# First half of layer 2: the hand-over of the projected node rows from VectorE to ScalarE, the settle counts of that loop, and a tidy-up of the signal list

A Trainium2 kernel in raw Bass, reviewed for correctness before it was run.

## The reference

~~~python
import numpy as np
import jax
import jax.numpy as jnp
def _softmax(x, axis=-1):
    return jax.nn.softmax(x, axis=axis)
def _gelu(x):
    return jax.nn.gelu(x, approximate=True)
def _silu(x):
    return jax.nn.silu(x)
def _sigmoid(x):
    return jax.nn.sigmoid(x)
def _layernorm(x, axis=-1, eps=1e-05):
    m = jnp.mean(x, axis=axis, keepdims=True)
    v = jnp.var(x, axis=axis, keepdims=True)
    return (x - m) / jnp.sqrt(v + eps)
def _scatter_add(tgt, idx, src, axis=0):
    return tgt.at[idx].add(src)
def _segment_sum(src, seg, n):
    return jax.ops.segment_sum(src, seg, n)
kernel_name = 'mk_gnn_preln_d4_gnn_r64_dad785'
def setup_inputs(seed: int=0):
    np.random.seed(seed)
    _w = jnp.asarray
    def _rec_inputs():
        import jax
        import jax.numpy as jnp
        _gk = jax.random.key(seed)
        x = -0.0005121 + 1.001 * jax.random.normal(jax.random.fold_in(_gk, 1), (100000, 32), jnp.float32)
        src = jax.random.randint(jax.random.fold_in(_gk, 2), (50000,), 0, 100000, jnp.int32)
        dst = jnp.minimum((100000 * jax.random.uniform(jax.random.fold_in(_gk, 3), (50000,)) ** 2.0).astype(jnp.int32), 99999)
        _o = jnp.argsort(dst, stable=True)
        src = src[_o]
        dst = dst[_o]
        edge_attr3_2x32 = -8.16379e-05 + 0.999858 * jax.random.normal(jax.random.fold_in(_gk, 12), (50000, 2, 32), jnp.float32)
        return (x, src, dst, edge_attr3_2x32)
    x, src, dst, edge_attr3_2x32 = _rec_inputs()
    def _L0_gnn_setup():
        import jax, jax.numpy as jnp
        import numpy as np
        import math
        N_NODES = 100000
        N_EDGES = 25000
        IN_DIM = 32
        OUT_DIM = 32
        key = jax.random.key(seed)
        k1, k2, k3, k4 = jax.random.split(key, 4)
        X = jax.random.normal(k1, (N_NODES, IN_DIM), dtype=jnp.float32)
        src_idx = jax.random.randint(k2, (N_EDGES,), 0, N_NODES, dtype=jnp.int64)
        dst_idx = jax.random.randint(k3, (N_EDGES,), 0, N_NODES, dtype=jnp.int64)
        stdv = 1.0 / math.sqrt(OUT_DIM)
        W = jax.random.uniform(k4, (IN_DIM, OUT_DIM), dtype=jnp.float32, minval=-stdv, maxval=stdv)
        return {'X': X, 'W': W, 'src_idx': src_idx, 'dst_idx': dst_idx}
    _L0_gnn_all = _L0_gnn_setup()
    _L0_gnn_in = {k: v for k, v in _L0_gnn_all.items() if k in ('W',)}
    del _L0_gnn_all
    def _L1_gnn_setup():
        import jax, jax.numpy as jnp
        import numpy as np
        N = 50000
        E = 25000
        H = 2
        F = 32
        IN = 32
        OUT = 32
        NEG_SLOPE = 0.2
        key = jax.random.key(seed)
        ks = jax.random.split(key, 11)
        s = 0.1
        return {'feat': jax.random.normal(ks[0], (N, IN), jnp.float32), 'r_feat': jax.random.normal(ks[1], (E, H, F), jnp.float32), 'src': jax.random.randint(ks[2], (E,), 0, N), 'dst': jax.random.randint(ks[3], (E,), 0, N), 'W1': jax.random.normal(ks[4], (IN, OUT), jnp.float32) * s, 'b1': jnp.zeros((OUT,), jnp.float32), 'W2s': jax.random.normal(ks[5], (IN, H * F), jnp.float32) * s, 'b2s': jnp.zeros((H * F,), jnp.float32), 'W2d': jax.random.normal(ks[6], (IN, H * F), jnp.float32) * s, 'b2d': jnp.zeros((H * F,), jnp.float32), 'attn': jax.random.normal(ks[7], (1, H, F), jnp.float32) * s}
    _L1_gnn_all = _L1_gnn_setup()
    _L1_gnn_in = {k: v for k, v in _L1_gnn_all.items() if k in ('W1', 'b1', 'W2s', 'b2s', 'W2d', 'b2d', 'attn')}
    del _L1_gnn_all
    def _L2_gnn_setup():
        import jax, jax.numpy as jnp
        import numpy as np
        N = 100000
        E = 25000
        IN_C, HID, OUT_C = (32, 64, 32)
        def _mean_aggregate(x, src, dst, num_nodes):
            summed = jax.ops.segment_sum(x[src], dst, num_segments=num_nodes)
            deg = jax.ops.segment_sum(jnp.ones((src.shape[0],), x.dtype), dst, num_segments=num_nodes)
            return summed / jnp.maximum(deg, 1.0)[:, None]
        def _sage_conv(x, src, dst, W_l, b, W_r):
            agg = _mean_aggregate(x, src, dst, x.shape[0])
            return agg @ W_l + b + x @ W_r
        key = jax.random.key(seed)
        ks = jax.random.split(key, 8)
        x = jax.random.normal(ks[0], (N, IN_C), dtype=jnp.float32)
        edge_index = jax.random.randint(ks[1], (2, E), 0, N, dtype=jnp.int64)
        s1 = 1.0 / np.sqrt(IN_C)
        s2 = 1.0 / np.sqrt(HID)
        W1_l = jax.random.uniform(ks[2], (IN_C, HID), jnp.float32, -s1, s1)
        b1 = jnp.zeros((HID,), jnp.float32)
        W1_r = jax.random.uniform(ks[3], (IN_C, HID), jnp.float32, -s1, s1)
        W2_l = jax.random.uniform(ks[4], (HID, OUT_C), jnp.float32, -s2, s2)
        b2 = jnp.zeros((OUT_C,), jnp.float32)
        W2_r = jax.random.uniform(ks[5], (HID, OUT_C), jnp.float32, -s2, s2)
        return {'x': x, 'edge_index': edge_index, 'W1_l': W1_l, 'b1': b1, 'W1_r': W1_r, 'W2_l': W2_l, 'b2': b2, 'W2_r': W2_r}
    _L2_gnn_all = _L2_gnn_setup()
    _L2_gnn_in = {k: v for k, v in _L2_gnn_all.items() if k in ('W1_l', 'b1', 'W1_r', 'W2_l', 'b2', 'W2_r')}
    del _L2_gnn_all
    def _L3_gnn_setup():
        import jax, jax.numpy as jnp
        import numpy as np
        N_NODES = 100000
        N_EDGES = 25000
        IN_FEATS = 32
        OUT_FEATS = 32
        key = jax.random.key(seed)
        k1, k2, k3, k4, k5 = jax.random.split(key, 5)
        feature = jax.random.normal(k1, (N_NODES, IN_FEATS), dtype=jnp.float32)
        src = jax.random.randint(k2, (N_EDGES,), 0, N_NODES, dtype=jnp.int64)
        dst = jax.random.randint(k3, (N_EDGES,), 0, N_NODES, dtype=jnp.int64)
        dst = jnp.where(dst == src, (dst + 1) % N_NODES, dst)
        W = jax.random.normal(k4, (OUT_FEATS, IN_FEATS), dtype=jnp.float32) / np.sqrt(IN_FEATS)
        bias = jnp.zeros((OUT_FEATS,), dtype=jnp.float32)
        return {'feature': feature, 'src': src, 'dst': dst, 'W': W, 'bias': bias}
    _L3_gnn_all = _L3_gnn_setup()
    _L3_gnn_in = {k: v for k, v in _L3_gnn_all.items() if k in ('W', 'bias')}
    del _L3_gnn_all
    return {'x': x, 'src': src, 'dst': dst, 'edge_attr3_2x32': edge_attr3_2x32, 'L0_gnn_W': _L0_gnn_in['W'], 'L1_gnn_W1': _L1_gnn_in['W1'], 'L1_gnn_b1': _L1_gnn_in['b1'], 'L1_gnn_W2s': _L1_gnn_in['W2s'], 'L1_gnn_b2s': _L1_gnn_in['b2s'], 'L1_gnn_W2d': _L1_gnn_in['W2d'], 'L1_gnn_b2d': _L1_gnn_in['b2d'], 'L1_gnn_attn': _L1_gnn_in['attn'], 'L2_gnn_W1_l': _L2_gnn_in['W1_l'], 'L2_gnn_b1': _L2_gnn_in['b1'], 'L2_gnn_W1_r': _L2_gnn_in['W1_r'], 'L2_gnn_W2_l': _L2_gnn_in['W2_l'], 'L2_gnn_b2': _L2_gnn_in['b2'], 'L2_gnn_W2_r': _L2_gnn_in['W2_r'], 'L3_gnn_W': _L3_gnn_in['W'], 'L3_gnn_bias': _L3_gnn_in['bias']}
def reference(x, src, dst, edge_attr3_2x32, L0_gnn_W, L1_gnn_W1, L1_gnn_b1, L1_gnn_W2s, L1_gnn_b2s, L1_gnn_W2d, L1_gnn_b2d, L1_gnn_attn, L2_gnn_W1_l, L2_gnn_b1, L2_gnn_W1_r, L2_gnn_W2_l, L2_gnn_b2, L2_gnn_W2_r, L3_gnn_W, L3_gnn_bias):
    import jax
    import jax.numpy as jnp
    def _L0_gnn_ref(X, W, src_idx, dst_idx):
        import jax, jax.numpy as jnp
        import numpy as np
        import math
        N_NODES = 100000
        N_EDGES = 25000
        IN_DIM = 32
        OUT_DIM = 32
        agg = jax.ops.segment_sum(X[src_idx], dst_idx, num_segments=N_NODES)
        return agg @ W
    def _L1_gnn_ref(feat, r_feat, src, dst, W1, b1, W2s, b2s, W2d, b2d, attn):
        import jax, jax.numpy as jnp
        import numpy as np
        N = 50000
        E = 25000
        H = 2
        F = 32
        IN = 32
        OUT = 32
        NEG_SLOPE = 0.2
        n = feat.shape[0]
        feat_src = (feat @ W2s + b2s).reshape(n, H, F)
        feat_dst = (feat @ W2d + b2d).reshape(n, H, F)
        en = feat_src[src]
        ev = feat_dst[dst]
        e = jax.nn.leaky_relu(en + ev, negative_slope=NEG_SLOPE)
        e = jnp.sum(e * attn, axis=-1, keepdims=True)
        m = jax.ops.segment_max(e, dst, num_segments=n)
        m = jnp.where(jnp.isfinite(m), m, 0.0)
        ee = jnp.exp(e - m[dst])
        denom = jax.ops.segment_sum(ee, dst, num_segments=n)
        alpha = ee / jnp.maximum(denom[dst], 1e-09)
        msg = jax.nn.softmax(en * r_feat * alpha, axis=-1)
        g_agg = jax.ops.segment_sum(msg, dst, num_segments=n)
        g_sum = jnp.sum(g_agg, axis=1)
        rst = (feat + g_sum) @ W1 + b1
        return rst
    def _L2_gnn_ref(x, edge_index, W1_l, b1, W1_r, W2_l, b2, W2_r):
        import jax, jax.numpy as jnp
        import numpy as np
        N = 100000
        E = 25000
        IN_C, HID, OUT_C = (32, 64, 32)
        def _mean_aggregate(x, src, dst, num_nodes):
            summed = jax.ops.segment_sum(x[src], dst, num_segments=num_nodes)
            deg = jax.ops.segment_sum(jnp.ones((src.shape[0],), x.dtype), dst, num_segments=num_nodes)
            return summed / jnp.maximum(deg, 1.0)[:, None]
        def _sage_conv(x, src, dst, W_l, b, W_r):
            agg = _mean_aggregate(x, src, dst, x.shape[0])
            return agg @ W_l + b + x @ W_r
        src, dst = (edge_index[0], edge_index[1])
        h = jax.nn.relu(_sage_conv(x, src, dst, W1_l, b1, W1_r))
        return _sage_conv(h, src, dst, W2_l, b2, W2_r)
    def _L3_gnn_ref(feature, src, dst, W, bias):
        import jax, jax.numpy as jnp
        import numpy as np
        N_NODES = 100000
        N_EDGES = 25000
        IN_FEATS = 32
        OUT_FEATS = 32
        n = feature.shape[0]
        loops = jnp.arange(n, dtype=src.dtype)
        src_all = jnp.concatenate([src, loops])
        dst_all = jnp.concatenate([dst, loops])
        deg = jax.ops.segment_sum(jnp.ones_like(dst_all, dtype=feature.dtype), dst_all, num_segments=n)
        deg = jnp.maximum(deg, 1.0)[:, None]
        inv_sqrt_deg = jax.lax.rsqrt(deg)
        h = jnp.einsum('ni,oi->no', feature * inv_sqrt_deg, W)
        agg = jax.ops.segment_sum(h[src_all], dst_all, num_segments=n)
        out = jax.nn.relu(agg * inv_sqrt_deg + bias)
        return out
    edge_index = jnp.stack([src, dst])
    h = jnp.maximum(_layernorm(x, axis=-1), 0.0)
    x = x + _L0_gnn_ref(h, L0_gnn_W, src, dst)
    h = jnp.maximum(_layernorm(x, axis=-1), 0.0)
    x = x + _L1_gnn_ref(h, edge_attr3_2x32, src, dst, L1_gnn_W1, L1_gnn_b1, L1_gnn_W2s, L1_gnn_b2s, L1_gnn_W2d, L1_gnn_b2d, L1_gnn_attn)
    h = jnp.maximum(_layernorm(x, axis=-1), 0.0)
    x = x + _L2_gnn_ref(h, edge_index, L2_gnn_W1_l, L2_gnn_b1, L2_gnn_W1_r, L2_gnn_W2_l, L2_gnn_b2, L2_gnn_W2_r)
    h = jnp.maximum(_layernorm(x, axis=-1), 0.0)
    x = x + _L3_gnn_ref(h, src, dst, L3_gnn_W, L3_gnn_bias)
    return x
_drawn_inputs = setup_inputs
def setup_inputs(seed=0):
    import zlib
    import numpy as np
    out = dict(_drawn_inputs(seed))
    spreads = {'L1_gnn_b1': (0.0, 0.1),
     'L1_gnn_b2s': (0.0, 0.8),
     'L1_gnn_b2d': (0.0, 0.8),
     'L2_gnn_b1': (0.0, 0.1),
     'L2_gnn_b2': (0.0, 0.1),
     'L3_gnn_bias': (0.0, 0.1)}
    factors = {'edge_attr3_2x32': 8.0, 'L1_gnn_W2s': 8.0, 'L1_gnn_W2d': 8.0, 'L1_gnn_attn': 8.0}
    for name, (base, spread) in spreads.items():
        noise = np.random.default_rng([zlib.crc32(name.encode()), seed]).standard_normal(out[name].shape)
        drawn = base * np.exp(spread * noise) if base else spread * noise
        out[name] = jnp.asarray(drawn.astype(out[name].dtype))
    for name, factor in factors.items():
        out[name] = (out[name] * factor).astype(out[name].dtype)
    return out
~~~

## The kernel before

This version passed the check below.

Parts that the change does not touch are left out, as marked.

~~~python
import numpy as np
from contextlib import ExitStack
import concourse.bass as bass
from concourse import mybir
F32 = mybir.dt.float32
BF16 = mybir.dt.bfloat16
F16 = mybir.dt.float16
I32 = mybir.dt.int32
U32 = mybir.dt.uint32
ALU = mybir.AluOpType
ACT = mybir.ActivationFunctionType
AX = mybir.AxisListType.X
P = 128
F = 32
GROUPS = 4
HALVES = 2
Q = GROUPS * HALVES
SPAN = HALVES * P
CHUNK = GROUPS * SPAN
LINE = 512
NODE_COLS = 16
RING = 2
SLOTS = 4
FAR = 1.0e30
EPS = 1e-5
SLOPE = 0.2
# ... lines 27 to 61 left out
class Order:
# ... lines 63 to 76 left out
    def close(self, turns=1):
        self.before += self.k * turns
    def enter_turn(self, eng, turn, per_turn):
        self.eng, self.k = eng, 0
        self.base = self.before if turn.i is None else self.before + (turn.i * turn.unroll + turn.n) * per_turn
    def leave_turn(self, turn, per_turn):
        if turn.i is None:
            self.before += self.k
# ... lines 85 to 150 left out
def build(nc, d, NC):
# ... lines 152 to 154 left out
    with ExitStack() as ctx:
        def sb(name, shape, dt=F32):
            return ctx.enter_context(nc.sbuf_tensor(name, shape, dt))
        k.bank = [ctx.enter_context(nc.psum_tensor(f"bank{n}", [P, 512], F32)) for n in range(8)]
# ... lines 159 to 202 left out
        k.line_f = sb("line_f", [k.SP, LINE])
        k.line_b = sb("line_b", [k.SP, LINE])
        k.line_diag = sb("line_diag", [k.SP, k.SP])
        k.logits = sb("logits", [P, 8, NC * 2])
        k.alpha = sb("alpha", [P, NC, 2 * Q])
        def sem(name):
            return ctx.enter_context(nc.semaphore(name))
        k.dve, k.act, k.pool = Order(sem("dve_done")), Order(sem("act_done")), Order(sem("pool_done"))
        def signal(name, unit=1):
            return Signal(sem(name), unit)
        k.loaded = signal("loaded", 16)
        k.prepared = signal("prepared")
        k.dst_set = signal("dst_set")
        k.line_carried = signal("line_carried")
        k.line_scanned = signal("line_scanned")
        k.turned = signal("turned")
        k.turned_used = signal("turned_used")
        k.gathered = [signal(f"gathered{n}", 16 * Q) for n in range(SLOTS)]
        k.index_set = signal("index_set")
        k.gather_started = signal("gather_started")
        k.ring_free = [signal(f"ring_free{n}") for n in range(SLOTS)]
        k.rows_ready = signal("rows_ready")
        k.columns_ready = signal("columns_ready")
        k.scanned_alone = signal("scanned_alone")
        k.carried = signal("carried")
        k.scanned = signal("scanned")
        k.projected = signal("projected")
        k.projected_used = signal("projected_used")
        k.e_ln, k.n_ln = NormSignals(signal, "e"), NormSignals(signal, "n")
        k.e_out = signal("e_out")
        k.e_stored = [signal(f"e_stored{n}", 16) for n in range(RING)]
        k.e_loaded = [signal(f"e_loaded{n}", 16) for n in range(RING)]
        k.e_load_used = signal("e_load_used")
        k.n_loaded = [signal(f"n_loaded{n}", 16) for n in range(RING)]
        k.n_load_used = signal("n_load_used")
        k.h_loaded = [signal(f"h_loaded{n}", 16) for n in range(RING)]
        k.x_loaded = [signal(f"x_loaded{n}", 16) for n in range(SLOTS)]
        k.x_stored = [signal(f"x_stored{n}", 16) for n in range(RING)]
        k.n_out = signal("n_out")
        k.n_out2 = signal("n_out2")
        k.n_stored = [signal(f"n_stored{n}", 16) for n in range(RING)]
        k.n_rows = signal("n_rows")
        k.n_columns = signal("n_columns")
        k.n_columns_kept = signal("n_columns_kept")
        k.n_hidden = signal("n_hidden")
        k.n_hidden_kept = signal("n_hidden_kept")
        k.n_projected = signal("n_projected")
        k.e_columns = signal("e_columns")
        k.e_columns_kept = signal("e_columns_kept")
        k.e_hidden = signal("e_hidden")
        k.e_hidden_kept = signal("e_hidden_kept")
        k.e_projected = signal("e_projected")
        k.e_gap = signal("e_gap")
        k.e_en = signal("e_en")
        k.e_state = signal("e_state")
        k.e_logits = signal("e_logits")
        k.e_logits_kept = signal("e_logits_kept")
        k.weighted = signal("weighted")
        k.raised = signal("raised")
        k.summed = signal("summed")
        k.counted = signal("counted")
        k.onehot = signal("onehot")
        k.scattered = [signal(f"scattered{n}", 16 * Q) for n in range(SLOTS)]
        k.sort_dve = Order(sem("sort_dve_done"))
        k.sort = SortSemaphores(sem)
        k.dst_sorted = nc.dram_tensor("dst_sorted", (k.EP + 2,), I32).ap()
        k.src_sorted = nc.dram_tensor("src_sorted", (k.EP,), I32).ap()
        k.attr_sorted = nc.dram_tensor("attr_sorted", (k.EP, 2 * F), F32).ap()
        k.t01 = nc.dram_tensor("table01", (k.NP + k.EP, F + 1), F32).ap()
        k.t2 = nc.dram_tensor("table2", (k.NP + k.EP, F), F32).ap()
        k.t2b = nc.dram_tensor("table2b", (k.NP + k.EP, F), F32).ap()
        k.t3 = nc.dram_tensor("table3", (k.NP + k.EP, F), F32).ap()
        k.xa = nc.dram_tensor("nodes_after1", (k.NP, F), F32).ap()
        k.xb = nc.dram_tensor("nodes_after2", (k.NP, F), F32).ap()
        k.gap_rows = nc.dram_tensor("edge_gaps", (k.EP, 2 * F), F32).ap()
# ... lines 278 to 280 left out
        with ExitStack() as inner:
            ring = inner.enter_context(nc.sbuf_tensor("dest_ring", [P, SLOTS, Q, F], F32))
            index_ring = inner.enter_context(nc.sbuf_tensor("dest_index_ring", [P, SLOTS, Q], U32))
            prepare_edges(k, ring, index_ring)
            gather_destinations(k, ring, index_ring)
        with ExitStack() as inner:
            k.sums0 = inner.enter_context(nc.sbuf_tensor("sums0", [P, NC * SPAN], F32))
# ... lines 288 to 294 left out
def allocator(k, ctx, phase):
    def sb(name, shape, dt=F32):
        return ctx.enter_context(k.nc.sbuf_tensor(f"{phase}_{name}", shape, dt))
# ... lines 298 to 331 left out
FORWARD, FORWARD_BEFORE, BACKWARD, BACKWARD_AFTER = range(4)
# ... lines 333 to 716 left out
def gather_destinations(k, ring, index_ring):
    nc, d, NC, JN = k.nc, k.d, k.NC, k.JN
    half = JN // 2
    with ExitStack() as ctx:
# ... lines 721 to 741 left out
        LATEST, EARLIER = 1, 4
        kept_alone = max(NC - (NC + LATEST) // 2 + EARLIER, SLOTS)
        counts = [k.bank[0][:, 0:half], k.bank[1][:, 0:half]]
        with nc.Block() as block:
# ... lines 746 to 773 left out
            def _(dve):
# ... lines 775 to 817 left out
                for turn in skewed(dve, NC, LATEST):
# ... lines 819 to 822 left out
                    for c in turn.late(1):
                        dve.wait_ge(*k.n_stored[c.place].at(c.uses + 1))
                        dve.tensor_copy(table[:, c.place, :, F].bitcast(I32), pos[:, bass.ds(c.n * NODE_COLS, NODE_COLS)])
                        ln_scale(dve, k, k.n_ln, c.n, NODE_COLS, t[c.place], table[:, c.place, :, 0:F]
                                 ).then_inc(k.n_out.sem, 1)
                    for c in turn.late(0):
                        ln_variance(dve, k, k.n_ln, c.n, t[c.place])
# ... lines 830 to 849 left out
            def _(sp):
# ... lines 851 to 860 left out
                for turn in skewed(sp, NC, LATEST):
# ... lines 862 to 865 left out
                    for c in turn.late(1):
                        sp.wait_ge(*k.n_out.at(c.n + 1))
                        sp.dma_start(node_rows(k.t01, c.n, k.NP), table[:, c.place, :, :].rearrange("p n f -> p (n f)")
                                     ).then_inc(k.n_stored[c.place].sem, 16)
# ... lines 870 to 881 left out
def layer0(k):
    nc, d, NC = k.nc, k.d, k.NC
    with ExitStack() as ctx:
# ... lines 885 to 900 left out
        LATEST = 3
        with nc.Block() as block:
# ... lines 903 to 936 left out
            def _(pe):
                for turn in skewed(pe, NC, LATEST):
# ... lines 939 to 944 left out
                    for c in turn.late(1):
# ... lines 946 to 948 left out
                        for part in range(4):
                            at = slice(part * P, (part + 1) * P)
                            pe.matmul(n_projected[:, at], n_kept[:, c.place, at], k.w1[:], start=True, stop=False)
                            last = pe.matmul(n_projected[:, at], k.ones_row[:], k.b1_row[:], start=False, stop=True)
                        last.then_inc(k.n_projected.sem, 1)
                    for c in turn.late(0):
                        pe_carry(pe, k, s, c.n, s.last(c.place), carry)
# ... lines 956 to 961 left out
            def _(dve):
# ... lines 963 to 968 left out
                for turn in skewed(dve, NC, LATEST):
                    order.enter_turn(dve, turn, 6)
                    for c in turn.late(2):
                        dve.wait_ge(*k.n_loaded[c.place].at(c.uses + 1))
                        dve.wait_ge(*k.n_projected.at(c.n + 1))
                        order.settle(dve.tensor_tensor(n_x[:, c.place, :], n_x[:, c.place, :], n_projected[:], ALU.add))
                        ln_centre(dve, k, k.n_ln, n_x[:, c.place, :].rearrange("p (n f) -> p n f", f=F), NODE_COLS,
                                  tn[c.place])
                        dve.wait_ge(*k.e_stored[c.place].at(c.uses + 1))
                        ln_scale(dve, k, k.e_ln, c.n, Q, te[c.place], out[:, c.place, :, 0:F]).then_inc(k.e_out.sem, 1)
                    for c in turn.late(1):
                        dve.wait_ge(*k.projected.at(c.n + 1))
# ... lines 981 to 985 left out
                    for c in turn.late(3):
                        dve.wait_ge(*k.n_stored[c.place].at(c.uses + 1))
                        ln_scale(dve, k, k.n_ln, c.n, NODE_COLS, tn[c.place], n_out[:, c.place, :, :]).then_inc(k.n_out.sem, 1)
                    for c in turn.late(0):
                        dve_scan(dve, k, c.n, columns, carry, s.sums[:, c.place, :])
# ... lines 991 to 996 left out
            def _(sp):
# ... lines 998 to 1007 left out
                for turn in skewed(sp, NC, LATEST):
# ... lines 1009 to 1012 left out
                    for c in turn.late(2):
                        sp.wait_ge(*k.n_ln.centred.at(c.n + 1))
                        sp.dma_start(node_rows(k.xa, c.n, k.NP), n_x[:, c.place, :]).then_inc(k.x_stored[c.place].sem, 16)
                        sp.wait_ge(*k.e_out.at(c.n + 1))
                        sp.dma_start(edge_rows(k.t01, k.NP, c.n), out[:, c.place, :, :].rearrange("p q f -> p (q f)")
                                     ).then_inc(k.e_stored[c.place].sem, 16)
                    for c in turn.late(3):
                        if c.ahead:
                            sp.wait_ge(*k.x_stored[c.place].at(c.uses + 1))
                            fetch_x(c.n + RING, c.place)
                        sp.wait_ge(*k.n_out.at(c.n + 1))
                        sp.dma_start(node_rows(k.t2, c.n, k.NP), n_out[:, c.place, :, :].rearrange("p n f -> p (n f)")
                                     ).then_inc(k.n_stored[c.place].sem, 16)
# ... lines 1026 to 1051 left out
def layer1_logits(k):
    nc, d, NC = k.nc, k.d, k.NC
    with ExitStack() as ctx:
# ... lines 1055 to 1071 left out
        REV = NC - 1
        LATEST = 4
        with nc.Block() as block:
# ... lines 1075 to 1081 left out
            def _(act):
                start_ring(act, k, k.table_index, index_ring, REV)
                for turn in skewed(act, NC, LATEST, SLOTS):
# ... lines 1085 to 1102 left out
                    for m in turn.late(3):
                        act.wait_ge(*k.e_hidden.at(m.n + 1))
                        act.activation(hidden[:, m.place, 0, :], z[:], ACT.Identity, bias=k.bz[:, 0:1])
                        act.activation(hidden[:, m.place, 1, :], z[:], ACT.Relu, bias=k.bz[:, 0:1]
                                       ).then_inc(k.e_hidden_kept.sem, 1)
                    for m in turn.late(1):
                        act.wait_ge(*k.e_ln.centred.at(m.n + 1))
# ... lines 1110 to 1116 left out
            def _(pe):
                for turn in skewed(pe, NC, LATEST):
                    for m in turn.late(4):
                        pe.wait_ge(*k.e_hidden_kept.at(m.n + 1))
                        if not m.first:
                            pe.wait_ge(*k.e_logits_kept.at(m.n))
# ... lines 1123 to 1132 left out
                    for m in turn.late(3):
                        pe.wait_ge(*k.e_columns_kept.at(m.n + 1))
                        for j in range(2):
# ... lines 1136 to 1138 left out
                            last = pe.matmul(z[:, at], k.w2d[:, j * P:(j + 1) * P], kept[:, m.place, 0:SPAN],
                                             start=False, stop=True)
                        last.then_inc(k.e_hidden.sem, 1)
                        if not m.first:
                            pe.wait_ge(*k.e_gap.at(m.n))
# ... lines 1144 to 1158 left out
                    for m in turn.late(2):
                        pe.wait_ge(*k.rows_ready.at(m.n + 1))
                        pe_turn(pe, k, rows, both[:, SPAN:2 * SPAN])
                        pe.wait_ge(*k.e_out.at(m.n + 1))
                        pe_turn(pe, k, h1[:, m.place, :, :].rearrange("p q f -> p (q f)"), both[:, 0:SPAN]
                                ).then_inc(k.e_columns.sem, 1)
            @block.vector
            def _(dve):
# ... lines 1167 to 1170 left out
                for turn in skewed(dve, NC, LATEST):
                    order.enter_turn(dve, turn, 8)
                    for m in turn.late(2):
                        ln_scale(dve, k, k.e_ln, m.n, Q, t[m.place], h1[:, m.place, :, :]).then_inc(k.e_out.sem, 1)
                    for m in turn.late(4):
                        dve.wait_ge(*k.e_loaded[m.place].at(m.uses + 1))
# ... lines 1177 to 1309 left out
def layer1_sums(k):
    nc, NC = k.nc, k.NC
    with ExitStack() as ctx:
# ... lines 1313 to 1328 left out
        LATEST = 5
        with nc.Block() as block:
# ... lines 1331 to 1388 left out
            def _(dve):
# ... lines 1390 to 1393 left out
                for turn in skewed(dve, NC, LATEST):
# ... lines 1395 to 1408 left out
                    for c in turn.late(5):
                        dve.wait_ge(*k.e_ln.rooted.at(c.n + 1))
                        dve.wait_ge(*k.e_stored[c.place].at(c.uses + 1))
                        dve.scalar_tensor_tensor(out[:, c.place, :, :], t[c.place].centred, 0.0,
                                                 spread(t[c.place].inv, Q, F), ALU.max, ALU.mult).then_inc(k.e_out.sem, 1)
                    for c in turn.late(4):
                        dve.wait_ge(*k.e_ln.squared.at(c.n + 1))
# ... lines 1416 to 1420 left out
            def _(sp):
# ... lines 1422 to 1427 left out
                for turn in skewed(sp, NC, LATEST):
# ... lines 1429 to 1432 left out
                    for c in turn.late(5):
                        sp.wait_ge(*k.e_out.at(c.n + 1))
                        sp.dma_start(edge_rows(k.t2, k.NP, c.n), out[:, c.place, :, :].rearrange("p q f -> p (q f)")
                                     ).then_inc(k.e_stored[c.place].sem, 16)
# ... lines 1437 to 1452 left out
def layer2_first(k):
    nc, d, NC = k.nc, k.d, k.NC
    with ExitStack() as ctx:
# ... lines 1456 to 1468 left out
        n_hidden = sb("n_hidden", [P, RING, 2, 4 * P])
        n_out = sb("n_out", [P, RING, NODE_COLS, F])
        columns, carry = k.bank[0][:, 0:SPAN], k.bank[0][:, SPAN:SPAN + 1]
        turned, e_hidden, e_rows = k.bank[1][:, 0:SPAN], k.bank[2], k.bank[3]
        n_columns, n_hid, n_rows = k.bank[4], (k.bank[5], k.bank[6]), (k.bank[7], k.bank[6])
        LATEST = 2
        with nc.Block() as block:
            @block.gpsimd
            def _(pool):
                for c, slot, i in chunks(pool, NC, ring=SLOTS):
                    pool.wait_ge(*k.index_set.at(c + 1))
                    pool.wait_ge(*k.ring_free[slot].at(i + 1))
                    gather(pool, k, k.t2, ring, index_ring, slot)
            @block.scalar
            def _(act):
                start_ring(act, k, k.table_index, index_ring)
                for turn in skewed(act, NC, LATEST, SLOTS):
                    for c in turn.late(2):
                        act.wait_ge(*k.n_hidden.at(c.n + 1))
                        for j in range(2):
                            last = act.activation(n_hidden[:, c.place, j, :], n_hid[j][:], ACT.Relu, bias=k.b1_col)
                        last.then_inc(k.n_hidden_kept.sem, 1)
                    for c in turn.late(1):
                        act.wait_ge(*k.e_hidden.at(c.n + 1))
                        act.activation(hidden[:, c.place, :, :].rearrange("p j n -> p (j n)"), e_hidden[:], ACT.Relu,
                                       bias=k.b1_col).then_inc(k.e_hidden_kept.sem, 1)
                    for c in turn.late(0):
                        act_next_index(act, k, k.table_index, index_ring, c)
                        act.wait_ge(*k.rows_ready.at(c.n + 1))
                        act.sem_inc(k.ring_free[c.slot].sem, 1)
                    for c in turn.late(2):
                        act.wait_ge(*k.e_state.at(c.n + 1))
                        act.wait_ge(*k.e_stored[c.place].at(c.uses + 1))
                        act.activation(out[:, c.place, :, :], e_rows[:].rearrange("p (n f) -> p n f", f=2 * F)[:, :, 0:F],
                                       ACT.Copy).then_inc(k.e_out.sem, 1)
                        act.wait_ge(*k.n_out.at(c.n + 1))
                        act.wait_ge(*k.n_stored[c.place].at(c.uses + 1))
                        for part in range(2):
                            last = act.activation(n_out[:, c.place, 8 * part:8 * part + 8, :],
                                                  n_rows[part][:].rearrange("p (n f) -> p n f", f=2 * F)[:, :, 0:F], ACT.Copy)
                        last.then_inc(k.n_out2.sem, 1)
                    for c in turn.late(0):
                        act.wait_ge(*k.e_columns.at(c.n + 1))
                        act.activation(kept[:, c.place, :], turned, ACT.Copy).then_inc(k.e_columns_kept.sem, 1)
                        act.wait_ge(*k.n_columns.at(c.n + 1))
                        act.activation(n_kept[:, c.place, :], n_columns[:], ACT.Copy).then_inc(k.n_columns_kept.sem, 1)
            @block.tensor
            def _(pe):
                for turn in skewed(pe, NC, LATEST):
                    for c in turn.late(2):
                        pe.wait_ge(*k.e_hidden_kept.at(c.n + 1))
                        if not c.first:
                            pe.wait_ge(*k.e_out.at(c.n))
                        for h in range(HALVES):
                            for j in range(2):
                                last = pe.matmul(e_rows[:, (2 * h + j) * P:(2 * h + j + 1) * P],
                                                 hidden[:, c.place, j, h * P:(h + 1) * P], k.w2lr[:], start=True, stop=True)
                        last.then_inc(k.e_projected.sem, 1)
                    for c in turn.late(1):
                        pe.wait_ge(*k.e_columns_kept.at(c.n + 1))
                        pe.wait_ge(*k.scanned.at(c.n + 1))
                        for j in range(2):
                            at = slice(j * SPAN, (j + 1) * SPAN)
                            pe.matmul(e_hidden[:, at], k.w1l[:, j * P:(j + 1) * P], s.sums[:, c.place, :], start=True, stop=False)
                            last = pe.matmul(e_hidden[:, at], k.w1r[:, j * P:(j + 1) * P], kept[:, c.place, :],
                                             start=False, stop=True)
                        last.then_inc(k.e_hidden.sem, 1)
                    for c in turn.late(0):
                        pe.wait_ge(*k.rows_ready.at(c.n + 1))
                        pe_turn(pe, k, rows, columns).then_inc(k.columns_ready.sem, 1)
                    for c in turn.late(2):
                        pe.wait_ge(*k.n_hidden_kept.at(c.n + 1))
                        for part in range(4):
                            for j in range(2):
                                last = pe.matmul(n_rows[part // 2][:, (part % 2 * 2 + j) * P:(part % 2 * 2 + j + 1) * P],
                                                 n_hidden[:, c.place, j, part * P:(part + 1) * P], k.w2lr[:],
                                                 start=True, stop=True)
                        last.then_inc(k.n_projected.sem, 1)
                    for c in turn.late(0):
                        pe_carry(pe, k, s, c.n, s.last(c.place), carry)
                        pe.wait_ge(*k.e_loaded[c.place].at(c.uses + 1))
                        pe_turn(pe, k, h2[:, c.place, :], turned).then_inc(k.e_columns.sem, 1)
                        pe.wait_ge(*k.h_loaded[c.place].at(c.uses + 1))
                        if not c.first:
                            pe.wait_ge(*k.n_columns_kept.at(c.n))
                        for part in range(4):
                            last = pe.transpose(n_columns[:, part * P:(part + 1) * P],
                                                n_h2[:, c.place, part * P:(part + 1) * P], k.ident[:])
                        last.then_inc(k.n_columns.sem, 1)
                    for c in turn.late(1):
                        if not c.first:
                            pe.wait_ge(*k.n_out2.at(c.n))
                        pe.wait_ge(*k.n_columns_kept.at(c.n + 1))
                        for j in range(2):
                            last = pe.matmul(n_hid[j][:], k.w1r[:, j * P:(j + 1) * P], n_kept[:, c.place, :],
                                             start=True, stop=True)
                        last.then_inc(k.n_hidden.sem, 1)
            @block.vector
            def _(dve):
                order = k.dve
                order.enter(dve)
                order.settle(dve.memset(s.sums[:], 0.0))
                order.close()
                for turn in skewed(dve, NC, LATEST, SLOTS):
                    order.enter_turn(dve, turn, 2)
                    for c in turn.late(0):
                        dve_average(dve, k, c, ring, rows)
                    for c in turn.late(2):
                        dve.wait_ge(*k.e_projected.at(c.n + 1))
                        order.settle(dve.tensor_tensor(xnew[:], e_rows[:].rearrange("p (n f) -> p n f", f=2 * F)[:, :, F:2 * F],
                                                       k.b2[:].unsqueeze(1).to_broadcast([P, Q, F]), ALU.add))
                        state = flat(k.state[:, bass.ds(c.n, 1), :])
                        dve.tensor_tensor(state, state, xnew[:].rearrange("p q f -> p (q f)"), ALU.add
                                          ).then_inc(k.e_state.sem, 1)
                    for c in turn.late(0):
                        dve_scan_alone(dve, k, s, c.n, columns)
                    for c in turn.late(2):
                        dve.wait_ge(*k.n_loaded[c.place].at(c.uses + 1))
                        dve.wait_ge(*k.n_projected.at(c.n + 1))
                        for part in range(2):
                            at = n_x[:, c.place, 8 * part:8 * part + 8, :]
                            last = dve.tensor_tensor(at, at, n_rows[part][:].rearrange("p (n f) -> p n f", f=2 * F)[:, :, F:2 * F],
                                                     ALU.add)
                        order.settle(last)
                        dve.tensor_tensor(n_x[:, c.place, :, :], n_x[:, c.place, :, :],
                                          k.b2[:].unsqueeze(1).to_broadcast([P, NODE_COLS, F]), ALU.add).then_inc(k.n_out.sem, 1)
                    for c in turn.late(0):
                        dve_scan(dve, k, c.n, columns, carry, s.sums[:, c.place, :])
                    order.leave_turn(turn, 2)
            @block.sync
            def _(sp):
                def fetch_x(c, place):
                    sp.dma_start(n_x[:, place, :, :].rearrange("p n f -> p (n f)"), node_rows(k.xa, c, k.NP)
                                 ).then_inc(k.n_loaded[place].sem, 16)
                def fetch_h(c, place):
                    sp.dma_start(n_h2[:, place, :], node_rows(k.t2, c, k.NP)).then_inc(k.h_loaded[place].sem, 16)
                    sp.dma_start(h2[:, place, :], edge_rows(k.t2, k.NP, c)).then_inc(k.e_loaded[place].sem, 16)
                for place in range(RING):
                    sp.sem_inc(k.n_stored[place].sem, 16)
                    sp.sem_inc(k.e_stored[place].sem, 16)
                    fetch_h(place, place)
                    fetch_x(place, place)
                for turn in skewed(sp, NC, LATEST):
                    for c in turn.late(2):
                        sp.wait_ge(*k.e_out.at(c.n + 1))
                        sp.dma_start(edge_rows(k.t2b, k.NP, c.n), out[:, c.place, :, :].rearrange("p q f -> p (q f)")
                                     ).then_inc(k.e_stored[c.place].sem, 16)
                        sp.wait_ge(*k.n_out.at(c.n + 1))
                        sp.dma_start(node_rows(k.xb, c.n, k.NP), n_x[:, c.place, :, :].rearrange("p n f -> p (n f)")
                                     ).then_inc(k.x_stored[c.place].sem, 16)
                        sp.wait_ge(*k.n_out2.at(c.n + 1))
                        sp.dma_start(node_rows(k.t2b, c.n, k.NP), n_out[:, c.place, :, :].rearrange("p n f -> p (n f)")
                                     ).then_inc(k.n_stored[c.place].sem, 16)
                    for c in turn.late(0):
                        if c.ahead:
                            sp.wait_ge(*k.n_columns.at(c.n + 1))
                            fetch_h(c.n + RING, c.place)
                    for c in turn.late(2):
                        if c.ahead:
                            sp.wait_ge(*k.x_stored[c.place].at(c.uses + 1))
                            fetch_x(c.n + RING, c.place)
                wait_ring(sp, k.x_stored, NC)
                wait_ring(sp, k.n_stored, NC, 1)
                wait_ring(sp, k.e_stored, NC, 1)
    close_ring(k.gathered, NC)
    close_ring(k.ring_free, NC, 1)
    for signal in (k.index_set, k.rows_ready, k.n_columns, k.n_columns_kept, k.e_columns, k.e_columns_kept, k.n_hidden,
                   k.n_hidden_kept, k.e_hidden, k.e_hidden_kept, k.n_out, k.n_out2, k.e_state, k.e_out, k.n_projected,
                   k.e_projected):
        signal.close(NC)
    close_sums(k)
    close_ring(k.n_loaded, NC)
    close_ring(k.h_loaded, NC)
    close_ring(k.x_stored, NC)
    close_ring(k.n_stored, NC, 1)
    close_ring(k.e_loaded, NC)
    close_ring(k.e_stored, NC, 1)
def layer2_second(k):
    nc, d, NC = k.nc, k.d, k.NC
    with ExitStack() as ctx:
        sb = allocator(k, ctx, "l2b")
        ring = sb("ring", [P, SLOTS, Q, F])
        index_ring = sb("index_ring", [P, SLOTS, Q], U32)
        rows = sb("rows", [P, SPAN])
        x3 = sb("x3", [P, RING, Q, F])
        h3 = sb("h3", [P, RING, Q, F])
        kept = sb("kept", [P, RING, SPAN])
        out = sb("out", [P, RING, SPAN])
        s = SumRing(sb)
        te = norm_ring(sb, "lne", Q)
        n_x = sb("n_x", [P, SLOTS, NODE_COLS * F])
        n_h3 = sb("n_h3", [P, NODE_COLS, F])
        n_kept = sb("n_kept", [P, RING, 4 * P])
        n_out = sb("n_out", [P, RING, NODE_COLS * F])
        n_final = sb("n_final", [P, RING, NODE_COLS * F])
        tn = norm_ring(sb, "lnn", NODE_COLS)
# ... lines 1665 to 1667 left out
        LATEST = 3
        with nc.Block() as block:
# ... lines 1670 to 1676 left out
            def _(act):
                start_ring(act, k, k.table_index, index_ring)
                for turn in skewed(act, NC, LATEST, SLOTS):
# ... lines 1680 to 1683 left out
                    for c in turn.late(2):
                        act.wait_ge(*k.n_projected.at(c.n + 1))
                        act.wait_ge(*k.n_stored[c.place].at(2 * (c.uses + 1)))
                        act.activation(n_out[:, c.place, :], n_rows[:], ACT.Copy).then_inc(k.n_out.sem, 1)
                    for c in turn.late(0):
                        act_next_index(act, k, k.table_index, index_ring, c)
                        act.wait_ge(*k.rows_ready.at(c.n + 1))
                        act.sem_inc(k.ring_free[c.slot].sem, 1)
                    for c in turn.late(3):
                        act.wait_ge(*k.e_projected.at(c.n + 1))
                        act.wait_ge(*k.e_stored[c.place].at(c.uses + 1))
                        act.activation(out[:, c.place, :], e_rows, ACT.Copy).then_inc(k.e_out.sem, 1)
                    for c in turn.late(1):
                        act.wait_ge(*k.n_columns.at(c.n + 1))
# ... lines 1698 to 1708 left out
            def _(pe):
                for turn in skewed(pe, NC, LATEST):
                    for c in turn.late(2):
                        pe.wait_ge(*k.n_columns_kept.at(c.n + 1))
                        if not c.first:
                            pe.wait_ge(*k.n_out.at(c.n))
                        for part in range(4):
                            at = slice(part * P, (part + 1) * P)
                            last = pe.matmul(n_rows[:, at], n_kept[:, c.place, at], k.w3[:], start=True, stop=True)
                        last.then_inc(k.n_projected.sem, 1)
                        if not c.first:
                            pe.wait_ge(*k.n_out2.at(c.n))
                        for part in range(4):
                            at = slice(part * P, (part + 1) * P)
# ... lines 1723 to 1731 left out
                    for c in turn.late(3):
                        pe.wait_ge(*k.e_columns_kept.at(c.n + 1))
                        if not c.first:
                            pe.wait_ge(*k.e_out.at(c.n))
                        pe_project(pe, kept[:, c.place, :], k.w3, e_rows).then_inc(k.e_projected.sem, 1)
                    for c in turn.late(1):
# ... lines 1738 to 1749 left out
            def _(dve):
# ... lines 1751 to 1754 left out
                for turn in skewed(dve, NC, LATEST, SLOTS):
# ... lines 1756 to 1765 left out
                    for c in turn.late(2):
                        dve.wait_ge(*k.n_hidden.at(c.n + 1))
                        dve.wait_ge(*k.n_stored[c.place].at(2 * (c.uses + 1)))
                        dve.scalar_tensor_tensor(n_final[:, c.place, :], n_biased[:], 0.0, n_x[:, c.slot, :], ALU.max, ALU.add
                                                 ).then_inc(k.n_out2.sem, 1)
                    for c in turn.late(1):
                        ln_scale(dve, k, k.n_ln, c.n, NODE_COLS, tn[c.place], n_h3[:]).then_inc(k.n_rows.sem, 1)
# ... lines 1773 to 1789 left out
            def _(sp):
# ... lines 1791 to 1797 left out
                for turn in skewed(sp, NC, LATEST, SLOTS):
                    for c in turn.late(2):
                        sp.wait_ge(*k.n_out.at(c.n + 1))
                        sp.dma_start(node_rows(k.t3, c.n, k.NP), n_out[:, c.place, :]).then_inc(k.n_stored[c.place].sem, 16)
                        sp.wait_ge(*k.n_out2.at(c.n + 1))
                        sp.dma_start(node_rows(d["out"], c.n, k.NP), n_final[:, c.place, :]
                                     ).then_inc(k.n_stored[c.place].sem, 16)
                        if c.gather_ahead:
                            fetch(c.n + SLOTS, c.slot)
                    for c in turn.late(3):
                        sp.wait_ge(*k.e_out.at(c.n + 1))
                        sp.dma_start(edge_rows(k.t3, k.NP, c.n), out[:, c.place, :]).then_inc(k.e_stored[c.place].sem, 16)
                wait_twice(sp, k.n_stored, NC, 1)
# ... lines 1811 to 1823 left out
def layer3(k):
    nc, d, NC = k.nc, k.d, k.NC
    with ExitStack() as ctx:
# ... lines 1827 to 1835 left out
        with nc.Block() as block:
            @block.gpsimd
            def _(pool):
                for turn in skewed(pool, NC, 2, SLOTS):
# ... lines 1840 to 1843 left out
                    for c in turn.late(2):
                        pool.wait_ge(*k.e_out.at(c.n + 1))
                        pool.sem_inc(k.gather_started.sem, 1)
                        for q in range(Q):
# ... lines 1848 to 1853 left out
            def _(act):
                start_ring(act, k, k.table_index, index_ring)
                for turn in skewed(act, NC, 0, SLOTS):
                    for c in turn.late(0):
# ... lines 1858 to 1862 left out
                        act.activation(store_ring[:, c.slot, :], flat(k.store_rows[:, bass.ds(c.n, 1), :]), ACT.Copy
                                       ).then_inc(k.e_state.sem, 1)
            @block.tensor
            def _(pe):
# ... lines 1867 to 1880 left out
            def _(dve):
# ... lines 1882 to 1885 left out
                for turn in skewed(dve, NC, 0, SLOTS):
                    order.enter_turn(dve, turn, 2)
                    for c in turn.late(0):
# ... lines 1889 to 1893 left out
                        order.settle(dve.tensor_tensor(t[:], t[:], k.b3[:].unsqueeze(1).to_broadcast([P, Q, F]), ALU.add))
                        dve.wait_ge(*k.e_state.at(c.n + 1))
                        dve.scalar_tensor_tensor(out[:, c.slot, :, :].rearrange("p q f -> p (q f)"),
                                                 t[:].rearrange("p q f -> p (q f)"), 0.0,
                                                 flat(k.state[:, bass.ds(c.n, 1), :]), ALU.max, ALU.add).then_inc(k.e_out.sem, 1)
                    order.leave_turn(turn, 2)
            @block.sync
# ... lines 1901 to 1909 left out
def layout(inputs):
# ... lines 1911 to 1914 left out
    NC = max(-(-edges // CHUNK), -(-(nodes + 1) // (NODE_COLS * P)), 3)
    NP, EP, JN = NC * NODE_COLS * P, NC * CHUNK, NC * NODE_COLS
# ... lines 1917 to 1939 left out
    a["bias_columns"] = np.stack([np.tile(w["L2_gnn_b1"], 2), np.tile(w["L1_gnn_b2s"], 2), np.tile(w["L1_gnn_b2d"], 2)],
                                 axis=1)
    a["L1_gnn_b1_row"] = np.tile(w["L1_gnn_b1"], GROUPS)[None, :]
    a["L1_gnn_b2s_row"] = np.tile(w["L1_gnn_b2s"], GROUPS)[None, :]
    a["L3_gnn_bias_row"] = np.tile(w["L3_gnn_bias"], GROUPS)[None, :]
# ... lines 1945 to 1964 left out
def kernel(**inputs):
# ... lines 1966 to 1969 left out
    d = {name: nc.dram_tensor(name, a.shape, mybir.dt.from_np(a.dtype), kind="ExternalInput").ap()
         for name, a in arrays.items()}
    d["out"] = nc.dram_tensor("out", (NC * NODE_COLS * P, F), F32, kind="ExternalOutput").ap()
# ... lines 1973 to 1976 left out
~~~

## The change

In `layer2_first`, ScalarE copies one half of the projected node rows out of PSUM, and it used to wait until VectorE had finished the whole node update, bias add included. The change adds a signal `n_read`, raised by VectorE's last read of `n_rows`, so that ScalarE can start its copy while VectorE still adds the bias in SBUF. VectorE waits on the same signal in place of one `order.settle`, so the loop's settle count drops from two to one per turn. Three signals taken to be unused are removed.

~~~diff
--- before.py
+++ after.py
@@ -226,21 +226,19 @@
         k.scanned_alone = signal("scanned_alone")
         k.carried = signal("carried")
         k.scanned = signal("scanned")
         k.projected = signal("projected")
-        k.projected_used = signal("projected_used")
         k.e_ln, k.n_ln = NormSignals(signal, "e"), NormSignals(signal, "n")
         k.e_out = signal("e_out")
         k.e_stored = [signal(f"e_stored{n}", 16) for n in range(RING)]
         k.e_loaded = [signal(f"e_loaded{n}", 16) for n in range(RING)]
-        k.e_load_used = signal("e_load_used")
         k.n_loaded = [signal(f"n_loaded{n}", 16) for n in range(RING)]
-        k.n_load_used = signal("n_load_used")
         k.h_loaded = [signal(f"h_loaded{n}", 16) for n in range(RING)]
         k.x_loaded = [signal(f"x_loaded{n}", 16) for n in range(SLOTS)]
         k.x_stored = [signal(f"x_stored{n}", 16) for n in range(RING)]
         k.n_out = signal("n_out")
         k.n_out2 = signal("n_out2")
+        k.n_read = signal("n_read")
         k.n_stored = [signal(f"n_stored{n}", 16) for n in range(RING)]
         k.n_rows = signal("n_rows")
         k.n_columns = signal("n_columns")
         k.n_columns_kept = signal("n_columns_kept")
@@ -1500,9 +1498,9 @@
                         act.wait_ge(*k.e_state.at(c.n + 1))
                         act.wait_ge(*k.e_stored[c.place].at(c.uses + 1))
                         act.activation(out[:, c.place, :, :], e_rows[:].rearrange("p (n f) -> p n f", f=2 * F)[:, :, 0:F],
                                        ACT.Copy).then_inc(k.e_out.sem, 1)
-                        act.wait_ge(*k.n_out.at(c.n + 1))
+                        act.wait_ge(*k.n_read.at(c.n + 1))
                         act.wait_ge(*k.n_stored[c.place].at(c.uses + 1))
                         for part in range(2):
                             last = act.activation(n_out[:, c.place, 8 * part:8 * part + 8, :],
                                                   n_rows[part][:].rearrange("p (n f) -> p n f", f=2 * F)[:, :, 0:F], ACT.Copy)
@@ -1569,9 +1567,9 @@
                 order.enter(dve)
                 order.settle(dve.memset(s.sums[:], 0.0))
                 order.close()
                 for turn in skewed(dve, NC, LATEST, SLOTS):
-                    order.enter_turn(dve, turn, 2)
+                    order.enter_turn(dve, turn, 1)
                     for c in turn.late(0):
                         dve_average(dve, k, c, ring, rows)
                     for c in turn.late(2):
                         dve.wait_ge(*k.e_projected.at(c.n + 1))
@@ -1588,14 +1586,15 @@
                         for part in range(2):
                             at = n_x[:, c.place, 8 * part:8 * part + 8, :]
                             last = dve.tensor_tensor(at, at, n_rows[part][:].rearrange("p (n f) -> p n f", f=2 * F)[:, :, F:2 * F],
                                                      ALU.add)
-                        order.settle(last)
+                        last.then_inc(k.n_read.sem, 1)
+                        dve.wait_ge(*k.n_read.at(c.n + 1))
                         dve.tensor_tensor(n_x[:, c.place, :, :], n_x[:, c.place, :, :],
                                           k.b2[:].unsqueeze(1).to_broadcast([P, NODE_COLS, F]), ALU.add).then_inc(k.n_out.sem, 1)
                     for c in turn.late(0):
                         dve_scan(dve, k, c.n, columns, carry, s.sums[:, c.place, :])
-                    order.leave_turn(turn, 2)
+                    order.leave_turn(turn, 1)
             @block.sync
             def _(sp):
                 def fetch_x(c, place):
                     sp.dma_start(n_x[:, place, :, :].rearrange("p n f -> p (n f)"), node_rows(k.xa, c, k.NP)
@@ -1632,9 +1631,9 @@
                 wait_ring(sp, k.e_stored, NC, 1)
     close_ring(k.gathered, NC)
     close_ring(k.ring_free, NC, 1)
     for signal in (k.index_set, k.rows_ready, k.n_columns, k.n_columns_kept, k.e_columns, k.e_columns_kept, k.n_hidden,
-                   k.n_hidden_kept, k.e_hidden, k.e_hidden_kept, k.n_out, k.n_out2, k.e_state, k.e_out, k.n_projected,
+                   k.n_hidden_kept, k.e_hidden, k.e_hidden_kept, k.n_out, k.n_out2, k.n_read, k.e_state, k.e_out, k.n_projected,
                    k.e_projected):
         signal.close(NC)
     close_sums(k)
     close_ring(k.n_loaded, NC)
~~~

## The check

The check is the build for the chip, then a run in the instruction-level simulator with its race detector on. The run must end, and the outputs must be finite and agree with the reference within bounds. The ways it can end:

A. it passes
B. a data race: two accesses to the same memory (SBUF, PSUM or DRAM) that nothing orders, a PSUM bank conflict among them
C. a semaphore race: a wait that different increments can meet, or an increment or clear that is not ordered with a wait and can change what the wait sees
D. deadlock or hang: instructions wait on each other for ever, whether the build finds the cycle, the simulator stops, or the run times out
E. NaN or inf turns up in an output or on the way
F. wrong values: finite, but they differ from the reference by more than the check allows
G. a read of memory that was never written or still holds another tile's data, or an access out of bounds
H. the build refuses the kernel: no space, an operand or instruction that the hardware rules do not allow, or a check of the builder such as low-precision accumulation
I. the chip stops the program with an error

## The review, before the run

**PSUM banks 7 and 6 (`n_rows`).** PE writes them in `late(2)`. VectorE reads columns F:2F of each 2F group, and ScalarE reads 0:F. These are different columns of the same banks, and the Trainium skill's PSUM page counts two engines reading one bank and quadrant at once as a collision. VectorE must therefore be finished before ScalarE starts.

`last.then_inc(k.n_read.sem, 1)` sits on the part 1 add, the final VectorE instruction to touch `n_rows`. The following bias add uses only `n_x` and `k.b2`, both in SBUF. Part 0 precedes part 1 on the same queue. One increment on the last of several instructions is the pattern this kernel already relies on, as in `tensor_copy` then `ln_scale(...).then_inc(k.n_out.sem, 1)` in `gather_destinations`.

**Next writers of those banks.** Bank 6 is also `n_hid[1]`. PE writes it for chunk c after `pe.wait_ge(*k.n_out2.at(c.n))`, which means ScalarE has copied chunk c-1. That copy waited on `n_read`, so both readers are done. PE writes `n_rows` for c after `n_hidden_kept.at(c.n + 1)`, which depends on `n_hidden` for c and so on the same `n_out2`. The bias add does not belong in this chain.

**`n_x`.** The two part adds write it and the bias add reads and rewrites it. The Trainium skill's VectorE page says a same-engine read-after-write needs a semaphore. `dve.wait_ge(*k.n_read.at(c.n + 1))` supplies it exactly where `order.settle(last)` did. SP still stores to `xb` after `k.n_out.at(c.n + 1)`, raised by the bias add. Refetch still waits on `x_stored`.

**`n_out` buffer.** ScalarE writes it after `n_stored[c.place]`, and SP stores it after `n_out2`. It never held bias-add data, so the earlier start exposes nothing.

**`xnew`.** It is a single buffer, rewritten each turn after the state add has read it. The removed settle also fenced that reuse. The `n_read` wait stands later in the same turn and fences the same instructions.

**Settle accounting.** The old `enter_turn(dve, turn, 2)` matched two settles per full turn: `xnew` and `last`. The helpers `dve_average`, `dve_scan_alone` and `dve_scan` therefore added none to `k.dve`. One remains, and both `enter_turn` and `leave_turn` say 1. Turns outside the dynamic loop add the actual `self.k`, so a prologue turn without `late(2)` adds 0.

**`n_read` counts.** 50000 edges in chunks of 1024 give NC = 49; 100001 node rows in blocks of 2048 also give 49. VectorE increments once per chunk, 49 in all. Waits ask for c+1, from 1 to 49, on VectorE and ScalarE. VectorE is the only incrementer, and the close list includes `k.n_read`.

**`n_out` count across phases.** VectorE raises it here and ScalarE raises it in `layer2_second`, and ScalarE no longer waits on it here. SP waits for every one of the 49 before the `xb` stores and drains `x_stored`. The next phase's ScalarE increments also follow later VectorE work that feeds PE. The two sets of increments stay ordered.

**Deadlock.** ScalarE now waits for an earlier event of the same VectorE stream. VectorE's new wait is on its own preceding instruction. No new cycle appears.

**Numerics, shapes, space.** Arithmetic and layouts are unchanged. Semaphores fall by a net two.

**Least trusted place.** The removal of `projected_used`, `e_load_used` and `n_load_used` deserves the least trust. No visible line uses them, but parts of `layer0` and `gather_destinations` are not shown. A leftover use would stop the build with a missing attribute. The visible waits, such as `k.e_out.at(c.n)` before PE reuses `e_rows`, show buffer reuse guarded by other signals, so these look dead.

Chances: A 93, B 2, C 1, D 1, E 0.3, F 0.7, G 0.5, H 1.2, I 0.3.

Forecast: A

## The result

The version passed the check.

## Which parts matter

Each of these was run through the same check:

- the change without its part at lines 230 to 230 (from `k.projected_used = signal("projected_used")`) of the kernel before: passed the check
- the change without its part at lines 1592 to 1592 (from `order.settle(last)`) of the kernel before: was refused by the build ("AssertionError: a turn has 2 steps /   line 290, in build: layer2_first(k) /   line 1564, in layer2_first: @block.vector")

## Why

The riskiest place is the pair of banks behind `n_rows`, `(k.bank[7], k.bank[6])`. PE fills them, VectorE adds columns F:2F of each group into `n_x`, and ScalarE copies columns 0:F to `n_out`. The two readers take different columns of the same banks, so they have to be kept apart in time.

The old ScalarE wait was `act.wait_ge(*k.n_out.at(c.n + 1))`, which came after the bias add. The new one is `act.wait_ge(*k.n_read.at(c.n + 1))`. The signal is raised by `last.then_inc(k.n_read.sem, 1)`, where `last` is the add for part 1. Part 0 stands before it in the same VectorE stream. The bias add that follows names only `n_x` and `k.b2`, so no VectorE access to `n_rows` is left for that chunk. Raising the signal on part 0 instead could have let ScalarE read bank 6 beside the part 1 add, which reads the same bank (not run).

The reuse of bank 6 as `n_hid[1]` is guarded further down the chain. For chunk c, PE waits on `n_out2.at(c.n)`, which ScalarE raises after its copy for chunk c-1. That copy waited on `n_read`, so both readers have finished before PE writes. PE can now be released while VectorE is still in the bias add. This is harmless, because the bias add does not use PSUM.

The second place is the dependence inside VectorE. The part adds write `n_x`, and the bias add reads it. `order.settle(last)` used to stand between them, and `dve.wait_ge(*k.n_read.at(c.n + 1))` now stands there. VectorE alone raises `n_read`, once per chunk, so the value c+1 can be met only by that chunk's own add. Raising the signal without this wait would have left the bias add with no fence (not run).

The third place is the settle count. `enter_turn` computes `self.base` from the turn number times `per_turn`, so `per_turn` has to equal the settles actually made in a full turn. One of the runs bears on this. With `order.settle(last)` put back while the count stayed at 1, the build stopped with "AssertionError: a turn has 2 steps", in `layer2_first`. That puts the old total at two, the `xnew` settle and this one, so the helpers in the turn add none. It also shows that the count is checked while the kernel is built. In the passing version one settle per turn is left, and both calls say 1.

There is no cycle of waits. In code order, PE's `n_rows` matmuls for a chunk (`late(2)`) stand before its `n_hid` matmuls for the next chunk (`late(1)`). VectorE's reads wait on the former, ScalarE's copy waits on VectorE, and PE waits on that copy's `n_out2` only at its later `n_hid` matmuls.

Of the removed signals, putting back `projected_used` still passed, so that removal is not needed for the pass. The pass itself shows that no executed code needs any of the three.

The evidence does not settle whether `k.n_read` had to be in the close list, since no other phase in view uses it. No run isolated the ScalarE wait either. The run that restored the settle also dropped the increment of `n_read`, but the build refused it before any wait could execute.

## On a chip

The Trainium skill's PSUM page says two engines reading one bank and quadrant together raise an error and can return wrong data, and that an increment attached to an engine instruction fires on its completion. On that page and the code, `n_read` keeps the VectorE and ScalarE reads of `n_rows` for a chunk apart on a chip too. No chip run is shown, and no timing shows what the earlier ScalarE start gains.

## The review in hindsight

The review was right. Two steps decided it: that `last.then_inc(k.n_read.sem, 1)` sits on "the final VectorE instruction to touch `n_rows`", and that the new wait stands "exactly where `order.settle(last)` did".

Its settle accounting inferred from the old count that the helpers "added none to `k.dve`". The run with the settle put back, refused with "a turn has 2 steps", bears that out.

It placed least trust in the removed signals, since a leftover use would have stopped the build. The pass closes that doubt.

One step was thinner than the rest. On `n_out` across phases it said that the next phase's increments "follow later VectorE work that feeds PE" without quoting a line. The argument beside it, that SP waits for every `n_out` value before its `xb` stores and then drains `x_stored`, can be read in the printed code.

## What to carry to other kernels

When a wait is moved to an earlier event of the producer, check that the new signal sits on or after the producer's last access to the shared PSUM bank that no other wait keeps apart from the consumer's, not merely on the last access to the columns the consumer reads. If the new signal also replaces a fence inside the producer's own stream, look for a wait at that same spot. Where a loop declares how many steps each turn makes, change that number with every step added or removed. Here the build refused a turn whose count did not match.
